# Windowed attention layer followed by top-two expert feed-forward over 1600 tokens

A Trainium2 kernel in raw Bass, and a series of changes to it. Each change is traced through the code, then its result is given.

The kernel runs attention over eight pairs of sequences in a software pipeline unrolled in Python, with the tensor, scalar, vector, GpSimd and sync engines each on its own stream, ordered by semaphores. For each pair the GpSimd engine scatters normalized rows with their token ids into `slots`, a DRAM buffer with one region per expert, and the sync engine appends a tail of pad rows to each region. The expert phase takes tiles of 448 rows: `xin` is loaded, transposed on the tensor engine, split into high and low parts, passed through gate, up and down products, and added into `out` by an indirect DMA. The first tile of expert 0 is assembled early: an `xin` load made before the last two scatters, plus their rows placed by one-hot matmuls. Expert loops run from `first[e]` to `first[e + 1]`, and semaphore counts follow the global tile index t.

## The inputs

The reference program's inputs, by name, type and shape:

~~~text
x: float32 [16, 100, 256]
ctx_1024: float32 [16, 361, 256]
L0_xattn_q_w: float32 [256, 256]
L0_xattn_q_b: float32 [256]
L0_xattn_k_w: float32 [256, 256]
L0_xattn_k_b: float32 [256]
L0_xattn_v_w: float32 [256, 256]
L0_xattn_v_b: float32 [256]
L0_xattn_o_w: float32 [256, 256]
L0_xattn_o_b: float32 [256]
L0_ffn_router_w: float32 [8, 256]
L0_ffn_gate_w: float32 [8, 1024, 256]
L0_ffn_up_w: float32 [8, 1024, 256]
L0_ffn_down_w: float32 [8, 256, 1024]
~~~

## The kernel

This version passes the check below. Parts that the changes do not touch are left out, as marked.

~~~python
from contextlib import ExitStack
import numpy as np
import concourse.bass as bass
from concourse import mybir
F32 = mybir.dt.float32
F32R = mybir.dt.float32r
BF16 = mybir.dt.bfloat16
I32 = mybir.dt.int32
U32 = mybir.dt.uint32
ALU = mybir.AluOpType
ACT = mybir.ActivationFunctionType
AX = mybir.AxisListType
B, S, D = 16, 100, 256
H, DH, WINDOW = 16, 16, 64
E, FF, TOPK = 8, 1024, 2
EPS = 1e-5
TOK = B * S
P = 128
DC = D // P
HC = H // DC
FC = FF // P
NPAIR = B // 2
PT = 2 * S
QH = 4
NQ = 2 * H // QH
GRP = 4
ROWS = 112
TILE = GRP * ROWS
MAXT = -(-TOK // TILE)
REGION = (MAXT + 1) * TILE
RW = D + 1
MAXTILES = TOPK * TOK // TILE + E
NEG = -1e30
WT = DC * FF
WC = WT // 2
WCH = 6
WE = 3 * WT
FIELD = 6
assert MAXTILES < 1 << FIELD
C_ID, C_TRI, C_ONE, C_MASK = 0, 128, 256, 384
C_ROPE = C_MASK + S
C_PAR = C_ROPE + 4 * S
C_EXP = C_PAR + 2
C_BASE = C_EXP + E
C_THR = C_BASE + E
C_LT = C_THR + E * MAXT
C_ALL = C_LT + (E + 1) * E
def shape_constants():
# ... lines 49 to 67 left out
    c[:, C_THR:C_LT] = np.tile(np.where(np.arange(MAXT), TILE * np.arange(MAXT), -1), E)
    c[:, C_LT:C_ALL] = (np.arange(E)[None, :] < np.arange(E + 1)[:, None]).ravel()
    rows = (np.arange(B)[None, :] * S + p[:, None]).astype(np.int32)
    pads = np.zeros((TILE, RW), np.float32)
    pads[:, D:] = (TOK + np.arange(TILE, dtype=np.int32))[:, None].view(np.float32)
    col = np.arange(TILE)
    slot = np.broadcast_to(col % ROWS * GRP + col // ROWS + 1, (S, TILE)).astype(np.float32)
    return c, rows, pads, np.ascontiguousarray(slot)
def build(nc, x, ctxT, wT, bT, brow, rwT, ffw, consts, rownum, padrows, slotno, out):
    ctx = ExitStack()
    with ctx:
        def sb(name, shape, dt=F32):
            return ctx.enter_context(nc.sbuf_tensor(name, shape, dt))
        def bank(name):
            return ctx.enter_context(nc.psum_tensor(name, [P, 512], F32))
        def sem(name):
            return ctx.enter_context(nc.semaphore(name))
        att_ctx = ctx.enter_context(ExitStack())
        def att_sb(name, shape, dt=F32):
            return att_ctx.enter_context(nc.sbuf_tensor(name, shape, dt))
        slots = nc.dram_tensor("slots", (E * REGION, RW), F32, kind="Internal").ap()
        cst = sb("cst", [P, C_ALL])
        rows_sb = sb("rows_sb", [P, B], I32)
        ident = cst[:, C_ID:C_ID + P]
        ident_bf = sb("ident_bf", [P, P], BF16)
        tri_bf = sb("tri_bf", [P, P], BF16)
        ones_bf = sb("ones_bf", [P, P], BF16)
        mask_bf = sb("mask_bf", [P, QH, S], BF16)
        attb = sb("attb", [P, 2, DC])
        biasrow = sb("biasrow", [S, 2, D])
# ... lines 98 to 103 left out
        rstd = sb("rstd", [S, 2])
        negmax = sb("negmax", [S, 4, QH])
        psums = sb("psums", [S, 2, H])
        rden = sb("rden", [S, 2, H])
# ... lines 108 to 110 left out
        rstd2 = sb("rstd2", [S, 2])
        xrow = sb("xrow", [S, 2, 2, RW])
        logits = sb("logits", [S, 2, E])
        top = sb("top", [S, NPAIR, 2, E])
# ... lines 115 to 136 left out
        meanw = sb("meanw", [P, E])
        counti = sb("counti", [1, E], I32)
        over = sb("over", [1, E, MAXT])
        ntile = sb("ntile", [1, E])
        upto = sb("upto", [1, E + 1, E])
        first_f = sb("first_f", [1, E + 1])
        first = sb("first", [1, E + 1], I32)
        plan = sb("plan", [1, E], I32)
        xin = sb("xin", [ROWS, GRP, RW])
        w_raw = sb("w_raw", [P, WE])
        w_hi0 = sb("w_hi0", [P, WE], F32R)
        w_lo0 = sb("w_lo0", [P, WE], F32R)
        slot_sb = att_sb("slot_sb", [S, TILE])
        here = att_sb("here", [S, 2])
        onehot = att_sb("onehot", [S, 2, TILE], F32R)
# ... lines 152 to 163 left out
        v_sb = att_sb("v_sb", [S, 2, 2, D])
        probs = att_sb("probs", [S, 3, QH, S])
        rdenx = att_sb("rdenx", [S, H, DH])
        probsT = att_sb("probsT", [S, 3, QH, S])
        rdenT = att_sb("rdenT", [P, DC, S])
        ev0 = att_sb("ev0", [P, DC, S])
        ev1 = att_sb("ev1", [P, DC, S])
        att = att_sb("att", [P, 2, DC, S])
        xn2T = att_sb("xn2T", [P, 2, DC, S])
        att_ctx.close()
        w_hi = [w_hi0, sb("w_hi1", [P, WE], F32R)]
        w_lo = [w_lo0, sb("w_lo1", [P, WE], F32R)]
        idnext = sb("idnext", [ROWS, GRP], I32)
        idnow = sb("idnow", [ROWS, GRP], I32)
        x_hi = sb("x_hi", [P, DC, TILE], F32R)
        x_lo = sb("x_lo", [P, DC, TILE], F32R)
        act = sb("act", [P, 2, TILE])
        h_sb = sb("h_sb", [P, 2, TILE])
        h_hi = sb("h_hi", [P, FC, TILE], F32R)
        h_lo = sb("h_lo", [P, FC, TILE], F32R)
        y_sb = sb("y_sb", [ROWS, GRP, D])
        b_small = bank("b_small")
        b_proj = bank("b_proj")
        b_o = bank("b_o")
        b_s = [bank(f"b_s{n}") for n in range(3)]
        b_pt = bank("b_pt")
        b_pv = bank("b_pv")
        b_gate = [b_s[0], b_s[1]]
        b_up = [b_s[2], b_pt]
        b_xt = [b_proj, b_pv]
        b_y = [b_o, b_small]
        wq, wk, wv, wo = (attw[:, n] for n in range(4))
        def tiles_of(engine, e):
            mask = (1 << FIELD) - 1
            word = engine.value_load(plan[0:1, bass.ds(e, 1)], min_val=0, max_val=(1 << 2 * FIELD) - 1)
            lo, hi = (engine.snap((word >> n * FIELD) & mask if n else word & mask) for n in range(2))
            return lo, hi, engine.snap((hi - 1) & mask)
        def wpart(w):
            return (w[:, 0:WT].rearrange("p (c f) -> p c f", c=DC),
                    w[:, WT:2 * WT].rearrange("p (c f) -> p c f", c=DC),
                    w[:, 2 * WT:3 * WT].rearrange("p (f d) -> p f d", d=D))
# ... lines 205 to 249 left out
        s_dl = sem("s_dl")
        s_et = sem("s_et")
        s_ch = sem("s_ch")
        s_rk = sem("s_rk")
        s_rkc = sem("s_rkc")
        s_dest = sem("s_dest")
        s_scat = [sem(f"s_scat{i}") for i in range(2)]
        s_pre = sem("s_pre")
        s_slot = sem("s_slot")
        s_early = sem("s_early")
        s_xrh = sem("s_xrh")
        s_xrl = sem("s_xrl")
        s_hot = sem("s_hot")
        s_placed6 = sem("s_placed6")
        s_wpair = sem("s_wpair")
        s_cnt = sem("s_cnt")
        s_wsum = sem("s_wsum")
        s_mean = sem("s_mean")
        s_tail = sem("s_tail")
        s_tails = [sem(f"s_tails{n}_") for n in range(2)]
        s_first = sem("s_first")
        s_raw = [sem(f"s_raw{k}_") for k in range(WCH)]
        s_whi = sem("s_whi")
        s_wlo = sem("s_wlo")
        s_in = sem("s_in")
        s_xt = [sem(f"s_xt{c}") for c in range(DC)]
        s_xhi = sem("s_xhi")
        s_xlo = sem("s_xlo")
        s_id = sem("s_id")
        s_gate = sem("s_gate")
        s_up = sem("s_up")
# ... lines 281 to 290 left out
        def tokens(i):
            return slice(i * PT, (i + 1) * PT)
        @block.sync
        def _(sp):
            def load_rows(n, lo, hi):
                sp.dma_start(ctx_all[:, :, lo * PT:hi * PT], ctxT[:, :, lo * PT:hi * PT]).then_inc(s_ctx[n], 16)
                sp.dma_start(x_all[:, 2 * lo:2 * hi, :], x[2 * lo:2 * hi].rearrange("b s d -> s b d")
                             ).then_inc(s_x[n], 16)
            load_rows(0, 0, 1)
            sp.dma_start(cst[:, :], consts).then_inc(s_cst, 16)
            load_rows(1, 1, 2)
            sp.dma_start(out[TOK:TOK + TILE, :], padrows[:, 0:D]).then_inc(s_pad, 16)
            def key_blocks(i):
                sp.wait_ge(s_krot, i + 1)
                if i >= 2:
                    sp.wait_ge(s_s, NQ * (i - 1))
                for c in range(DC):
                    for h in range(HC):
                        r = slice(h * DH, (h + 1) * DH)
                        sp.dma_start(kblk[r, i % 2, c, h, :],
                                     krot[r, 2 * c:2 * c + 2, :].rearrange("p b s -> p (b s)")
                                     ).then_inc(s_kblk[c], 16)
            def store_x2(i):
                sp.wait_ge(s_x2, i + 1)
                sp.dma_start(out[tokens(i), :].rearrange("(b s) d -> s b d", b=2),
                             x_all[:, 2 * i:2 * i + 2, :]).then_inc(s_out, 16)
            sp.wait_ge(s_zero, 3)
            key_blocks(0)
            load_rows(2, 2, NPAIR)
            for i in pairs:
                if i + 1 < NPAIR:
                    key_blocks(i + 1)
                if i == 1:
                    sp.dma_start(slots[0:TILE, :], padrows).then_inc(s_pre, 16)
                    sp.dma_start(slot_sb[:, :], slotno).then_inc(s_slot, 16)
                if i >= 1:
                    store_x2(i - 1)
            for q in s_scat:
                sp.wait_ge(q, 16 * TOPK * 2 * (NPAIR // 2 - 1))
            sp.dma_start(xin[:, :, :].rearrange("p g w -> p (g w)"),
                         slots[0:TILE, :].rearrange("(p g) w -> p (g w)", g=GRP)).then_inc(s_early, 16)
            store_x2(NPAIR - 1)
            def write_tail(e):
                n = sp.value_load(counti[0:1, e:e + 1], min_val=0, max_val=TOK)
                row = nc.s_assert_within(n + e * REGION, 0, E * REGION - TILE)
                sp.dma_start(slots[bass.ds(row, TILE), :].rearrange("(p g) w -> p (g w)", g=GRP),
                             padrows.rearrange("(p g) w -> p (g w)", g=GRP)).then_inc(s_tails[e % 2], 16)
            sp.wait_ge(s_tail, 1)
            write_tail(0)
            write_tail(1)
            sp.wait_ge(s_first, 1)
            for e in range(E):
                lo = sp.value_load(first[0:1, e:e + 1], min_val=0, max_val=MAXTILES)
                hi = sp.value_load(first[0:1, e + 1:e + 2], min_val=0, max_val=MAXTILES)
                if e == 0:
                    for q in s_scat:
                        sp.wait_ge(q, 16 * TOPK * 2 * (NPAIR // 2))
                    sp.wait_ge(s_xt[DC - 1], 2)
                sp.wait_ge(s_tails[e % 2], 16 * (e // 2 + 1))
                with sp.Fori(lo, hi) as t:
                    sp.wait_ge(s_xt[DC - 1], t + 1)
                    sp.wait_ge(s_id, t + 1)
                    row = nc.s_assert_within(e * REGION + (t - lo) * TILE, 0, E * REGION - TILE)
                    sp.dma_start(xin[:, :, :].rearrange("p g w -> p (g w)"),
                                 slots[bass.ds(row, TILE), :].rearrange("(p g) w -> p (g w)", g=GRP)
                                 ).then_inc(s_in, 16)
                if e + 2 < E:
                    write_tail(e + 2)
            total = sp.value_load(first[0:1, E:E + 1], min_val=1, max_val=MAXTILES)
            taken = sp.to_reg(total + 1)
            sp.wait_ge(s_xt[DC - 1], taken)
            sp.wait_ge(s_id, taken)
            sp.dma_start(xin[:, :, :].rearrange("p g w -> p (g w)"),
                         slots[0:TILE, :].rearrange("(p g) w -> p (g w)", g=GRP)).then_inc(s_in, 16)
            added = sp.to_reg(16 * GRP * total)
            sp.wait_ge(s_pad, 16)
            sp.wait_ge(s_out, 16 * NPAIR)
            sp.wait_ge(s_add, added)
        @block.tensor
        def _(pe):
            def quad(n):
                return n // (H // QH), n % (H // QH)
            def scores(i, n):
                N = NQ * i + n
                b, s = quad(n)
                c = s * QH // HC
                h = s * QH % HC
                if n == 0:
                    pe.wait_ge(s_qrot, i + 1)
                if n in (0, HC // QH):
                    pe.wait_ge(s_kblk[c], 16 * HC * (i + 1))
                if N >= 3:
                    pe.wait_ge(s_p, N - 2)
                o = b_s[N % 3][0:S, 0:QH * S]
                pe.matmul(o, ident_bf[0:S, 0:S], mask_bf[0:S].rearrange("p h s -> p (h s)"),
                          start=True, stop=False)
                pe.matmul(o, qrot[:, i % 2, 2 * c + b, :],
                          kblk[:, i % 2, c, h:h + QH, b * S:(b + 1) * S],
                          start=False, stop=True).then_inc(s_s, 1)
            def probs_transpose(N):
                pe.wait_ge(s_p, N + 1)
                if N:
                    pe.wait_ge(s_pTc, N)
                for h in range(QH):
                    m = pe.transpose(b_pt[0:S, h * S:(h + 1) * S], probs[:, N % 3, h, :], ident[0:S, 0:S])
                m.then_inc(s_pT, 1)
            def values(N):
                i, n = divmod(N, NQ)
                b, s = quad(n)
                c = s * QH // HC
                pe.wait_ge(s_pTc, N + 1)
                if n == 0:
                    pe.wait_ge(s_vc, i + 1)
                if s == 0 and 2 * i + b:
                    pe.wait_ge(s_att, 2 * i + b)
                for g in range(QH // 2):
                    j = (s * QH % HC) // 2 + g
                    m = pe.matmul(b_pv[32 * j:32 * j + 32, c * PT:(c + 1) * PT],
                                  v_sb[:, i % 2, b, c * P + 32 * j:c * P + 32 * j + 32],
                                  probsT[:, N % 3, 2 * g:2 * g + 2, :],
                                  start=True, stop=True)
                m.then_inc(s_pv, 1)
            def xn_transpose(i):
# ... lines 414 to 425 left out
            def small_free():
                if last_small:
                    pe.wait_ge(*last_small[0])
            def small_use(s, v):
                last_small[:] = [(s, v)]
            def project(i, w, rhs, done):
                for c in range(DC):
                    for k in range(DC):
                        m = pe.matmul(b_proj[:, c * PT:(c + 1) * PT], w[:, k, c * P:(c + 1) * P], rhs(k),
                                      start=(k == 0), stop=(k == DC - 1))
                m.then_inc(done, 1)
# ... lines 437 to 443 left out
            def q_project(i):
                if i == 0:
                    pe.wait_ge(s_w, 16 * 5)
                pe.wait_ge(s_xnTc, i + 1)
                pe.wait_ge(s_kc, i + 1)
                project(i, wq, lambda k: xnT[:, k, :], s_q)
# ... lines 450 to 457 left out
            def den_transpose(r):
                pe.wait_ge(s_rx, r + 1)
                small_free()
                for c in range(DC):
                    m = pe.transpose(b_small[:, c * S:(c + 1) * S],
                                     rdenx[:, c * HC:(c + 1) * HC, :].rearrange("p h d -> p (h d)"),
                                     ident[0:S, 0:S])
                m.then_inc(s_rT, 1)
                small_use(s_rTc, r + 1)
            def o_project(r):
                i, b = divmod(r, 2)
                pe.wait_ge(s_att, r + 1)
                if b == 0 and i:
                    pe.wait_ge(s_x2, i)
                for k in range(DC):
                    m = pe.matmul(b_o[0:S, b * D:(b + 1) * D], att[:, b, k, :], wo[:, k, :],
                                  start=(k == 0), stop=(k == DC - 1))
                m.then_inc(s_o, 1)
            def x2_transpose(i):
                pe.wait_ge(s_xr, i + 1)
                small_free()
                for b in range(2):
                    for c in range(DC):
                        m = pe.transpose(b_small[:, (2 * b + c) * S:(2 * b + c + 1) * S],
                                         xrow[:, i % 2, b, c * P:(c + 1) * P], ident[0:S, 0:S])
                m.then_inc(s_x2T, 1)
                small_use(s_x2Tc, i + 1)
            def route_logits(i):
                pe.wait_ge(s_x2Tc, i + 1)
                small_free()
                for b in range(2):
                    for c in range(DC):
                        m = pe.matmul(b_small[0:S, b * E:(b + 1) * E], xn2T[:, b, c, :], rw_sb[:, c, :],
                                      start=(c == 0), stop=(c == DC - 1))
                m.then_inc(s_lg, 1)
                small_use(s_lgc, i + 1)
            def ranks(i):
                pe.wait_ge(s_ch, i + 1)
                small_free()
                o = b_small[0:S, 0:2 * E]
                pe.matmul(o, tri_bf[0:S, 0:S], chosen[:, :, :].rearrange("p b e -> p (b e)"),
                          start=True, stop=False)
                pe.matmul(o, ones_bf[0:S, 0:S], before[:, 0:2, :].rearrange("p b e -> p (b e)"),
                          start=False, stop=True).then_inc(s_rk, 1)
                small_use(s_rkc, i + 1)
            def warm(count):
                for _ in range(count):
                    pe.matmul(b_s[0][0:S, 0:QH * S], ident_bf[0:S, 0:S], mask_bf[0:S].rearrange("p h s -> p (h s)"),
                              start=True, stop=True)
            def early_tile():
                pe.wait_ge(s_early, 16)
                for c in range(DC):
                    for g in range(GRP):
                        pe.matmul(b_xt[c][:, g * ROWS:(g + 1) * ROWS], xin[:, g, c * P:(c + 1) * P],
                                  ident[0:ROWS, 0:ROWS], is_transpose=True, start=(g == 0), stop=False,
                                  skip_group_check=True)
            def late_rows(i):
                last = i == NPAIR - 1
                pe.wait_ge(s_xrl, i - NPAIR + 3)
                for b in range(2):
                    pe.wait_ge(s_hot, 2 * (i - NPAIR + 2) + b + 1)
                    for c in range(DC):
                        for rows in (xr_hi, xr_lo):
                            m = pe.matmul(b_xt[c][:, 0:TILE], rows[:, i % 2, b, c * P:(c + 1) * P], onehot[:, b, :],
                                          start=False, stop=(last and b == 1 and rows is xr_lo),
                                          skip_group_check=True)
                        if last and b == 1:
                            m.then_inc(s_xt[c], 1)
                if not last:
                    m.then_inc(s_placed6, 1)
            for i in range(-1, NPAIR + 2):
                cur, nxt, prv, old = 0 <= i < NPAIR, i + 1 < NPAIR, 0 <= i - 1 < NPAIR, 0 <= i - 2
                for n in range(NQ):
                    N = NQ * i + n
                    for m in ((N - 4,) if n % 4 == 0 else (N - 3,) if n % 4 == 2 else ()):
                        if 0 <= m < NQ * NPAIR:
                            values(m)
                    if cur:
                        scores(i, n)
                    if n == 5 and i == NPAIR:
                        warm(5)
                        early_tile()
                        warm(3)
                    if n == 5 and 0 <= i - 2 < NPAIR:
                        ranks(i - 2)
                    if n == 2 and prv:
                        den_transpose(2 * i - 1)
                    if n == 0 and i == NPAIR + 1:
                        warm(3)
                    if n == 0 and 0 <= i - 2 < NPAIR:
                        x2_transpose(i - 2)
                    if n == 0 and i == NPAIR + 1:
                        warm(2)
                    if n == 3 and nxt:
                        q_project(i + 1)
                    if 0 <= N - 2 < NQ * NPAIR:
                        probs_transpose(N - 2)
                    if n == 6 and cur:
                        den_transpose(2 * i)
                    if n == 0 and prv:
                        o_project(2 * i - 2)
                    if n == 6 and nxt:
                        v_project(i + 1)
                    if n == (0 if i < 0 else 1) and nxt:
                        k_project(i + 1)
                    if n == 1 and nxt:
                        xn_transpose(i + 1)
                    if n == 3 and prv:
                        o_project(2 * i - 1)
                    if n % 4 in (0, 1) and 0 <= N - 3 < NQ * NPAIR:
                        values(N - 3)
                    if n == 2 and i == NPAIR:
                        warm(2)
                    if n == 2 and 0 <= i - 2 < NPAIR:
                        route_logits(i - 2)
                    if n == 2 and i == NPAIR:
                        warm(1)
                    if n == 2 and i == NPAIR + 1:
                        late_rows(NPAIR - 2)
            pe.wait_ge(s_ch, NPAIR)
            small_free()
            pe.matmul(b_small[:, 0:E], ones_bf[0:S, :], before[:, 2, :],
                      start=True, stop=True).then_inc(s_cnt, 1)
            warm(4)
            late_rows(NPAIR - 1)
            pe.wait_ge(s_wpair, NPAIR)
            pe.matmul(b_o[:, 0:E], cst[0:S, C_ONE:C_ONE + P], wacc[:, :],
                      start=True, stop=True).then_inc(s_wsum, 1)
            def tile_transpose(t):
                pe.wait_ge(s_in, 16 * (t + 1))
                for c in range(DC):
                    for g in range(GRP):
                        m = pe.transpose(b_xt[c][:, g * ROWS:(g + 1) * ROWS], xin[:, g, c * P:(c + 1) * P],
                                         ident[0:ROWS, 0:ROWS])
                    m.then_inc(s_xt[c], 1)
            def hidden(par, t, f):
                cols = slice(f * P, (f + 1) * P)
                for which, banks, done in ((0, b_gate, s_gate), (1, b_up, s_up)):
# ... lines 596 to 603 left out
                    m.then_inc(done, 1)
            def project_down(par, t, f, groups=range(GRP)):
                pe.wait_ge(s_hlo, FC * t + f + 1)
                if f == 0:
                    pe.wait_ge(s_y, 2 * t + 2)
                wh, wl = wpart(w_hi[par])[2], wpart(w_lo[par])[2]
                for g in groups:
                    o = b_y[g // 2][0:ROWS, g % 2 * D:(g % 2 + 1) * D]
                    for k, (left, right) in enumerate(((h_hi, wh), (h_hi, wl), (h_lo, wh))):
                        m = pe.matmul(o, left[:, f, g * ROWS:(g + 1) * ROWS], right[:, f, :],
                                      start=(f == 0 and k == 0 and g % 2 == 0), stop=(f == FC - 1 and k == 2),
                                      skip_group_check=True)
                    if f == FC - 1 and g % 2:
                        m.then_inc(s_down, 1)
            def block(t, par, last):
# ... lines 619 to 625 left out
                        project_down(par, t, f - 3)
                for f in range(FC - 3, FC - 1):
                    project_down(par, t, f, range(3))
                project_down(par, t, FC - 1, range(2))
                for f in range(FC - 3, FC - 1):
                    project_down(par, t, f, (3,))
                project_down(par, t, FC - 1, range(2, GRP))
                if last:
                    tile_transpose(t + 1)
            warm(4)
            pe.wait_ge(s_first, 1)
            for e in range(E):
                lo, hi, _ = tiles_of(pe, e)
                pe.wait_ge(s_wlo, WCH * (e + 1))
                with pe.Fori(lo, hi) as t:
                    block(t, e % 2, e == E - 1)
        @block.scalar
        def _(act_e):
            a = act_e
# ... lines 645 to 660 left out
            def den_copy(r):
                a.wait_ge(s_rT, r + 1)
                if r >= 1:
                    a.wait_ge(s_att, r)
                nc.scalar.copy(rdenT[:, :, :].rearrange("p c s -> p (c s)"),
                               b_small[:, 0:DC * S]).then_inc(s_rTc, 1)
            def xn_copy(i):
                a.wait_ge(s_xnT, i + 1)
                if i >= 1:
                    a.wait_ge(s_q, i)
                nc.scalar.copy(xnT[:, :, :].rearrange("p c t -> p (c t)"),
                               b_small[:, 0:DC * PT]).then_inc(s_xnTc, 1)
            def x2_copy(i):
                a.wait_ge(s_x2T, i + 1)
                if i >= 1:
                    a.wait_ge(s_lg, i)
                nc.scalar.copy(xn2T[:, :, :, :].rearrange("p b c s -> p (b c s)"),
                               b_small[:, 0:DC * PT]).then_inc(s_x2Tc, 1)
            def top_exponentials(i):
                a.wait_ge(s_dl, i + 1)
                if i >= 2:
                    a.wait_ge(s_wpair, i - 1)
                nc.scalar.activation(etop[:, i % 2], delta[:, i % 2], ACT.Exp).then_inc(s_et, 1)
            def rows_high(i):
                a.wait_ge(s_xr, i + 1)
                nc.scalar.copy(xr_hi[:, i % 2], xrow[:, i % 2, :, 0:D]).then_inc(s_xrh, 1)
            def weights_high(e, par, k):
                a.wait_ge(s_raw[k], 16 * (e + 2))
                cols = slice(k * WC, (k + 1) * WC)
                nc.scalar.copy(w_hi[1 - par][:, cols], w_raw[:, cols]).then_inc(s_whi, 1)
            a.wait_ge(s_wk, 32)
            for i in range(-1, NPAIR + 2):
                cur, nxt, prv = 0 <= i < NPAIR, i + 1 < NPAIR, 0 <= i - 1 < NPAIR
                for n in range(NQ):
                    N = NQ * i + n
# ... lines 696 to 699 left out
                    if 0 <= N - 2 < NQ * NPAIR:
                        M = N - 2
# ... lines 702 to 704 left out
                        nc.scalar.copy(probsT[:, M % 3].rearrange("p h s -> p (h s)"),
                                       b_pt[0:S, 0:QH * S]).then_inc(s_pTc, 1)
                    if n == 5 and 0 <= i - 2 < NPAIR:
                        top_exponentials(i - 2)
# ... lines 709 to 718 left out
                    if cur:
# ... lines 720 to 723 left out
                        if n % 4 == 0 and r >= 2:
                            a.wait_ge(s_rx, r - 1)
                        for h in range(QH):
                            k = n % 4 * QH + h
                            m = nc.scalar.activation(probs[:, N % 3, h, :], b_s[N % 3][0:S, h * S:(h + 1) * S],
                                                     ACT.Exp, bias=negmax[:, N % 4, h:h + 1],
                                                     accum_out=psums[:, r % 2, k:k + 1])
# ... lines 731 to 739 left out
            def x_high(t):
                for c in range(DC):
                    a.wait_ge(s_xt[c], t + 1 + c)
                    nc.scalar.copy(x_hi[:, c, :], b_xt[c][:, 0:TILE]).then_inc(s_xhi, 1)
            def silu(t, f):
                a.wait_ge(s_gate, FC * t + f + 1)
                nc.scalar.activation(act[:, f % 2, :], b_gate[f % 2][:, 0:TILE], ACT.Silu).then_inc(s_act, 1)
            def hidden_high(t, f):
                a.wait_ge(s_h, FC * t + f + 1)
                nc.scalar.copy(h_hi[:, f, :], h_sb[:, f % 2, :]).then_inc(s_hhi, 1)
            def reload(e, k):
                a.wait_ge(s_wlo, WCH * (e + 1) + k + 1)
                a.dma_start(w_raw[:, k * WC:(k + 1) * WC],
                            ffw[e + 2][:, k * WC:(k + 1) * WC]).then_inc(s_raw[k], 16)
            def take_output(t, e):
                a.wait_ge(s_idnow, t + 1)
                a.wait_ge(s_mean, 1)
                for n in range(GRP // 2):
                    a.wait_ge(s_down, 2 * t + n + 1)
                    nc.scalar.activation(y_sb[:, 2 * n:2 * n + 2, :].rearrange("p g d -> p (g d)"),
                                         b_y[n][0:ROWS, :], ACT.Copy, scale=meanw[0:ROWS, e:e + 1]
                                         ).then_inc(s_y, 1)
            def step(t, e, par, split, again):
# ... lines 763 to 775 left out
            def expert(e, par, again):
                lo, hi, end = tiles_of(a, e)
                step(lo, e, par, True, again)
                with a.If(end - lo), a.Fori(lo + 1, hi) as t:
                    step(t, e, par, False, False)
            def last_expert(e, par):
                lo, hi, _ = tiles_of(a, e)
                with a.Fori(lo, hi) as t:
                    step(t, e, par, False, False)
# ... lines 785 to 793 left out
        def _(v):
            V = nc.vector
            links = [0]
            def link(ins):
                links[0] += 1
                ins.then_inc(dve, 1)
                v.wait_ge(dve, links[0])
            def bc(ap, shape):
                return ap.to_broadcast(shape)
# ... lines 803 to 811 left out
            def xn_stats(i):
                v.wait_ge(s_x[min(i, 2)], 16)
                norm_stats(x_all[:, 2 * i:2 * i + 2, :], stats, mv, s_var)
# ... lines 815 to 830 left out
            def k_rotate(i):
                if i:
                    for q in s_kblk:
                        v.wait_ge(q, 16 * HC * i)
                rotate(i, 1, s_kc, krot[:, :, :], s_krot)
            def q_rotate(i):
                if i >= 2:
                    v.wait_ge(s_s, NQ * (i - 1))
                rotate(i, 0, s_qc, qrot[:, i % 2], s_qrot)
            def v_write(i):
                v.wait_ge(s_v, i + 1)
                if i >= 2:
                    v.wait_ge(s_pv, NQ * (i - 1))
                V.tensor_tensor(v_sb[:, i % 2], b_proj[0:S, 0:2 * D].rearrange("p (b d) -> p b d", b=2),
                                bc(biasrow[:, 0:1, :], [S, 2, D]), ALU.add).then_inc(s_vc, 1)
            def den(r):
                v.wait_ge(s_p, 4 * r + 4)
                link(V.reciprocal(rden[:, r % 2, :], psums[:, r % 2, :]))
                if r:
                    v.wait_ge(s_rT, r)
                V.tensor_copy(rdenx[:, :, :], bc(rden[:, r % 2, :].unsqueeze(2), [S, H, DH])).then_inc(s_rx, 1)
# ... lines 852 to 900 left out
            def choose_counts(i):
                m = sel[:, i]
                link(V.tensor_tensor(chosen[:, :, :], m[:, 0:2, :], m[:, 2:4, :], ALU.add))
                link(V.tensor_tensor(before[:, 1, :], before[:, 0, :], chosen[:, 0, :], ALU.add))
                V.tensor_tensor(before[:, 2, :], before[:, 1, :], chosen[:, 1, :], ALU.add).then_inc(s_ch, 1)
            def places(i):
                v.wait_ge(s_rk, i + 1)
                V.tensor_tensor(place[:, :, :], b_small[0:S, 0:2 * E].rearrange("p (b e) -> p b e", b=2),
                                bc(cst[0:S, C_BASE:C_BASE + E].unsqueeze(1), [S, 2, E]), ALU.add
                                ).then_inc(s_rkc, 1)
                v.wait_ge(s_rkc, i + 1)
# ... lines 912 to 920 left out
            def rows_low(i):
                v.wait_ge(s_xrh, i - NPAIR + 3)
                V.tensor_tensor(xr_lo[:, i % 2], xrow[:, i % 2, :, 0:D], xr_hi[:, i % 2], ALU.subtract
                                ).then_inc(s_xrl, 1)
            def hot_columns(i):
                link(V.scalar_tensor_tensor(out=here[:, :], in0=place[:, :, 0], scalar=1.0, in1=chosen[:, :, 0],
                                            op0=ALU.add, op1=ALU.mult))
                if i == NPAIR - 2:
                    v.wait_ge(s_slot, 16)
                else:
                    v.wait_ge(s_placed6, 1)
                for b in range(2):
                    V.tensor_tensor(onehot[:, b, :], slot_sb[:, :], bc(here[:, b:b + 1], [S, TILE]), ALU.is_equal
                                    ).then_inc(s_hot, 1)
            def top_differences(i):
                if i >= 2:
                    v.wait_ge(s_et, i - 1)
                V.tensor_tensor(delta[:, i % 2].rearrange("p k b -> p b k"), top[:, i, :, 0:TOPK],
                                bc(top[:, i, :, 0:1], [S, 2, TOPK]), ALU.subtract).then_inc(s_dl, 1)
            def weights_low(e, par, k):
                v.wait_ge(s_whi, WCH * (e + 1) + k + 1)
                cols = slice(k * WC, (k + 1) * WC)
                V.tensor_tensor(w_lo[1 - par][:, cols], w_raw[:, cols], w_hi[1 - par][:, cols],
                                ALU.subtract).then_inc(s_wlo, 1)
            for n, free in enumerate((s_xt[DC - 1], s_id, s_y, s_y)):
                V.memset(credit[:, n:n + 1], 0.0).then_inc(free, 1)
            xn_stats(0)
            v.wait_ge(s_cst, 16)
            V.tensor_copy(ident_bf[:, :], cst[:, C_ID:C_ID + P]).then_inc(s_setup, 1)
            V.tensor_copy(tri_bf[:, :], cst[:, C_TRI:C_TRI + P]).then_inc(s_setup, 1)
            V.tensor_copy(ones_bf[:, :], cst[:, C_ONE:C_ONE + P]).then_inc(s_setup, 1)
            V.tensor_copy(mask_bf[:, :, :],
                          bc(cst[:, C_MASK:C_MASK + S].unsqueeze(1), [P, QH, S])).then_inc(s_setup, 1)
            for i in range(-1, NPAIR + 2):
                cur, nxt, prv, old = 0 <= i < NPAIR, i + 1 < NPAIR, 0 <= i - 1 < NPAIR, 0 <= i - 2
                for n in range(NQ):
                    N = NQ * i + n
                    if n == 3 and 0 <= i - 2 < NPAIR:
                        choose_masks(i - 2)
                    if cur:
# ... lines 961 to 963 left out
                        V.tensor_reduce(negmax[:, N % 4, :],
                                        b_s[N % 3][0:S, 0:QH * S].rearrange("p (h s) -> p h s", h=QH),
                                        AX.X, ALU.max, negate=True).then_inc(s_max, 1)
                    if n == 0 and nxt:
                        xn_write(i + 1)
# ... lines 969 to 1019 left out
            link(V.tensor_reduce(first_f[:, :], upto[:, :, :], AX.X, ALU.add))
            V.scalar_tensor_tensor(out=plan[:, :], in0=first_f[:, 1:E + 1], scalar=float(1 << FIELD),
                                   in1=first_f[:, 0:E], op0=ALU.mult, op1=ALU.add)
            V.tensor_copy(first[:, :], first_f[:, :]).then_inc(s_first, 1)
            V.tensor_copy(counti[:, :], cnt[0:1, :]).then_inc(s_tail, 1)
            def x_low(t):
                for c in range(DC):
                    v.wait_ge(s_xhi, DC * t + c + 1)
                    V.tensor_tensor(x_lo[:, c, :], b_xt[c][:, 0:TILE], x_hi[:, c, :], ALU.subtract).then_inc(s_xlo, 1)
            def take_ids(t):
                v.wait_ge(s_in, 16 * (t + 1))
                V.tensor_copy(idnext[:, :], xin[:, :, D:RW].rearrange("p g w -> p (g w)").bitcast(I32)
                              ).then_inc(s_id, 1)
            def gated(t, f):
                v.wait_ge(s_up, FC * t + f + 1)
                v.wait_ge(s_act, FC * t + f + 1)
                V.tensor_tensor(h_sb[:, f % 2, :], b_up[f % 2][:, 0:TILE], act[:, f % 2, :], ALU.mult).then_inc(s_h, 1)
            def hidden_low(t, f):
                v.wait_ge(s_hhi, FC * t + f + 1)
                V.tensor_tensor(h_lo[:, f, :], h_sb[:, f % 2, :], h_hi[:, f, :], ALU.subtract).then_inc(s_hlo, 1)
            def step(t, e, par, split):
                for f in range(FC):
                    gated(t, f)
                    hidden_low(t, f)
                    if split and f < WCH:
                        weights_low(e, par, f)
                    if e == 0 and split and f == FC - 5:
                        take_ids(0)
                    if f == FC - 2:
                        v.wait_ge(s_idnow, t + 1)
                        take_ids(t + 1)
                x_low(t + 1)
            def expert(e, par):
                lo, hi, end = tiles_of(v, e)
                step(lo, e, par, True)
                with v.If(end - lo), v.Fori(lo + 1, hi) as t:
                    step(t, e, par, False)
            def last_expert(e, par):
                lo, hi, _ = tiles_of(v, e)
                with v.Fori(lo, hi) as t:
                    step(t, e, par, False)
            x_low(0)
# ... lines 1062 to 1070 left out
        def _(g):
            G = nc.gpsimd
# ... lines 1073 to 1084 left out
            def pool_link(ins):
                ins.then_inc(pool_self, 1)
                ps[0] += 1
                g.wait_ge(pool_self, ps[0])
# ... lines 1089 to 1101 left out
                    G.tensor_tensor(wacc[:, :], wacc[:, :], whalf[:, 1, :], ALU.add).then_inc(s_wpair, 1)
                else:
                    G.tensor_tensor(wacc[:, :], whalf[:, 0, :], whalf[:, 1, :], ALU.add).then_inc(s_wpair, 1)
                g.wait_ge(s_wpair, i + 1)
            def scatter(i, columns=range(TOPK * 2)):
                g.wait_ge(s_dest, i + 1)
                if i == 0:
                    g.wait_ge(s_pre, 16)
                if i == NPAIR - 2:
                    g.wait_ge(s_early, 16)
                for c in columns:
                    G.indirect_dma_start(slots, bass.IndirectOffsetOnAxis(desti[:, i % 2, c:c + 1], 0),
                                         xrow[:, i % 2, c % 2, :], None).then_inc(s_scat[i % 2], 16)
            g.wait_ge(s_zero, 3)
            for i in range(-1, NPAIR + 2):
                if i + 1 < NPAIR:
                    if i == -1:
                        inverse_deviation(0, s_var, mv, ve, rstd, s_rstd, s_xn)
                    g.wait_ge(s_xn, i + 2)
# ... lines 1121 to 1140 left out
            total = g.value_load(first[0:1, E:E + 1], min_val=1, max_val=MAXTILES)
            with g.Fori(0, total) as t:
                taken, added = g.to_reg(t + 2), g.to_reg(16 * GRP * (t + 1))
                copied, halves = g.to_reg(t + 1), [g.to_reg(2 * t + 3 + n) for n in range(2)]
                g.wait_ge(s_first, 1)
                g.wait_ge(s_id, taken)
                G.tensor_copy(idnow[:, :], idnext[:, :]).then_inc(s_idnow, 1)
                g.wait_ge(s_first, 1)
                g.wait_ge(s_idnow, copied)
                for n in range(GRP):
                    if n % 2 == 0:
                        g.wait_ge(s_first, 1)
                        g.wait_ge(s_y, halves[n // 2])
                    G.indirect_dma_start(out, bass.IndirectOffsetOnAxis(idnow[:, n:n + 1], 0), y_sb[:, n, :], None,
                                         bounds_check=TOK + TILE - 1, oob_is_err=True,
                                         compute_op=ALU.add).then_inc(s_add, 16)
                g.wait_ge(s_first, 1)
                g.wait_ge(s_add, added)
def kernel(**inputs):
    import concourse.bacc as _bacc
    from concourse.bass_utils import run_bass_kernel_spmd as _run
    def arr(n):
        return np.asarray(inputs[n])
    def chunks(w):
        t = np.swapaxes(w, -1, -2)
        t = t.reshape(t.shape[:-2] + (t.shape[-2] // P, P, t.shape[-1]))
        return np.ascontiguousarray(np.swapaxes(t, -3, -2))
# ... lines 1168 to 1173 left out
    ffw = np.concatenate([chunks(arr(f"L0_ffn_{n}_w")).reshape(E, P, -1) for n in ("gate", "up", "down")], -1)
    consts, rownum, padrows, slotno = shape_constants()
    host = {"x": x, "ctxT": ctxT, "wT": wT, "bT": np.ascontiguousarray(bT), "brow": brow, "rwT": rwT,
            "ffw": ffw, "consts": consts, "rownum": rownum, "padrows": padrows,
            "slotno": slotno}
    nc = _bacc.Bacc("TRN2", target_bir_lowering=False, num_devices=1)
    args = [nc.dram_tensor(f"in_{k}", a.shape, mybir.dt.from_np(a.dtype), kind="ExternalInput").ap()
            for k, a in host.items()]
    out = nc.dram_tensor("out_0", (TOK + TILE, D), F32, kind="ExternalOutput").ap()
# ... lines 1183 to 1186 left out
~~~

## The check

Each version is built for the chip and then run in the instruction-level simulator with its race detector on. The run must end, and the outputs must be finite and agree with the reference within bounds. A version can fail by a data race (a PSUM bank conflict among them), a semaphore race, a deadlock, NaN or inf, wrong values, a read of memory that it has not written, or a refusal by the build. The simulator fills memory that was never written with NaN and refuses most reads of bytes that still belong to an earlier tile.

## Change 1, to the kernel above

~~~diff
--- before.py
+++ after.py
@@ -500,10 +500,6 @@
                 pe.matmul(o, ones_bf[0:S, 0:S], before[:, 0:2, :].rearrange("p b e -> p (b e)"),
                           start=False, stop=True).then_inc(s_rk, 1)
                 small_use(s_rkc, i + 1)
-            def warm(count):
-                for _ in range(count):
-                    pe.matmul(b_s[0][0:S, 0:QH * S], ident_bf[0:S, 0:S], mask_bf[0:S].rearrange("p h s -> p (h s)"),
-                              start=True, stop=True)
             def early_tile():
                 pe.wait_ge(s_early, 16)
                 for c in range(DC):
@@ -535,19 +531,13 @@
                     if cur:
                         scores(i, n)
                     if n == 5 and i == NPAIR:
-                        warm(5)
                         early_tile()
-                        warm(3)
                     if n == 5 and 0 <= i - 2 < NPAIR:
                         ranks(i - 2)
                     if n == 2 and prv:
                         den_transpose(2 * i - 1)
-                    if n == 0 and i == NPAIR + 1:
-                        warm(3)
                     if n == 0 and 0 <= i - 2 < NPAIR:
                         x2_transpose(i - 2)
-                    if n == 0 and i == NPAIR + 1:
-                        warm(2)
                     if n == 3 and nxt:
                         q_project(i + 1)
                     if 0 <= N - 2 < NQ * NPAIR:
@@ -566,19 +556,14 @@
                         o_project(2 * i - 1)
                     if n % 4 in (0, 1) and 0 <= N - 3 < NQ * NPAIR:
                         values(N - 3)
-                    if n == 2 and i == NPAIR:
-                        warm(2)
                     if n == 2 and 0 <= i - 2 < NPAIR:
                         route_logits(i - 2)
-                    if n == 2 and i == NPAIR:
-                        warm(1)
                     if n == 2 and i == NPAIR + 1:
                         late_rows(NPAIR - 2)
             pe.wait_ge(s_ch, NPAIR)
             small_free()
             pe.matmul(b_small[:, 0:E], ones_bf[0:S, :], before[:, 2, :],
                       start=True, stop=True).then_inc(s_cnt, 1)
-            warm(4)
             late_rows(NPAIR - 1)
             pe.wait_ge(s_wpair, NPAIR)
             pe.matmul(b_o[:, 0:E], cst[0:S, C_ONE:C_ONE + P], wacc[:, :],
@@ -632,7 +617,6 @@
                 project_down(par, t, FC - 1, range(2, GRP))
                 if last:
                     tile_transpose(t + 1)
-            warm(4)
             pe.wait_ge(s_first, 1)
             for e in range(E):
                 lo, hi, _ = tiles_of(pe, e)
~~~

The change deletes the helper `warm` and all its calls, so the tensor engine no longer issues the repeated mask matmuls into `b_s[0]`. Two things are to be checked: whether no later instruction relies on the data or the order that `warm` gave in `b_s[0]`, and whether the first `hidden` matmuls into `b_gate[0]` open their own group after the last softmax read of that bank.

The deleted calls are 24 matmuls with `start=True, stop=True`, without a wait or a `then_inc`, so no semaphore count changes. The last `scores` call on `b_s[0]` is N = 63; the earliest `warm` stood at N = 66. The exponentials and the `tensor_reduce` read `b_s[N % 3]` only under `if cur`, so up to N = 63. No instruction read or waited for the warm results.

At N = 65 PE still runs `probs_transpose(63)`, whose `pe.wait_ge(s_p, N + 1)` needs 64. `scores` relies on the same count to reuse a bank, so every `hidden` matmul comes behind the last softmax read. The mask matmul of `scores` has the same output columns and `start=True` as `warm` had, so the written bits that `hidden` meets are unchanged; only the data differ. `block(t, 0, False)` is emitted alike for experts 0, 2, 4 and 6, and from expert 2 on `b_gate[0]` holds old gate sums. Those same first matmuls overwrite them in the passing kernel, so stale scores are overwritten too.

Verdict: it passes the check.

Result: the version passed the check.

## Change 2, on top of change 1

~~~diff
--- before.py
+++ after.py
@@ -173,6 +173,7 @@
         att_ctx.close()
         w_hi = [w_hi0, sb("w_hi1", [P, WE], F32R)]
         w_lo = [w_lo0, sb("w_lo1", [P, WE], F32R)]
+        ids0 = sb("ids0", [ROWS, GRP, 2])
         idnext = sb("idnext", [ROWS, GRP], I32)
         idnow = sb("idnow", [ROWS, GRP], I32)
         x_hi = sb("x_hi", [P, DC, TILE], F32R)
@@ -256,7 +257,7 @@
         s_scat = [sem(f"s_scat{i}") for i in range(2)]
         s_pre = sem("s_pre")
         s_slot = sem("s_slot")
-        s_early = sem("s_early")
+        s_ids = sem("s_ids")
         s_xrh = sem("s_xrh")
         s_xrl = sem("s_xrl")
         s_hot = sem("s_hot")
@@ -266,7 +267,7 @@
         s_wsum = sem("s_wsum")
         s_mean = sem("s_mean")
         s_tail = sem("s_tail")
-        s_tails = [sem(f"s_tails{n}_") for n in range(2)]
+        s_tails = sem("s_tails")
         s_first = sem("s_first")
         s_raw = [sem(f"s_raw{k}_") for k in range(WCH)]
         s_whi = sem("s_whi")
@@ -328,13 +329,13 @@
             for q in s_scat:
                 sp.wait_ge(q, 16 * TOPK * 2 * (NPAIR // 2 - 1))
             sp.dma_start(xin[:, :, :].rearrange("p g w -> p (g w)"),
-                         slots[0:TILE, :].rearrange("(p g) w -> p (g w)", g=GRP)).then_inc(s_early, 16)
+                         slots[0:TILE, :].rearrange("(p g) w -> p (g w)", g=GRP)).then_inc(s_in, 16)
             store_x2(NPAIR - 1)
             def write_tail(e):
                 n = sp.value_load(counti[0:1, e:e + 1], min_val=0, max_val=TOK)
                 row = nc.s_assert_within(n + e * REGION, 0, E * REGION - TILE)
                 sp.dma_start(slots[bass.ds(row, TILE), :].rearrange("(p g) w -> p (g w)", g=GRP),
-                             padrows.rearrange("(p g) w -> p (g w)", g=GRP)).then_inc(s_tails[e % 2], 16)
+                             padrows.rearrange("(p g) w -> p (g w)", g=GRP)).then_inc(s_tails, 16)
             sp.wait_ge(s_tail, 1)
             write_tail(0)
             write_tail(1)
@@ -345,9 +346,11 @@
                 if e == 0:
                     for q in s_scat:
                         sp.wait_ge(q, 16 * TOPK * 2 * (NPAIR // 2))
-                    sp.wait_ge(s_xt[DC - 1], 2)
-                sp.wait_ge(s_tails[e % 2], 16 * (e // 2 + 1))
-                with sp.Fori(lo, hi) as t:
+                sp.wait_ge(s_tails, 16 * (e + 1))
+                if e == 0:
+                    sp.dma_start(ids0[:, :, :], slots[0:TILE, D - 1:RW].rearrange("(p g) w -> p g w", g=GRP)
+                                 ).then_inc(s_ids, 16)
+                with sp.Fori(lo + (e == 0), hi) as t:
                     sp.wait_ge(s_xt[DC - 1], t + 1)
                     sp.wait_ge(s_id, t + 1)
                     row = nc.s_assert_within(e * REGION + (t - lo) * TILE, 0, E * REGION - TILE)
@@ -501,7 +504,7 @@
                           start=False, stop=True).then_inc(s_rk, 1)
                 small_use(s_rkc, i + 1)
             def early_tile():
-                pe.wait_ge(s_early, 16)
+                pe.wait_ge(s_in, 16)
                 for c in range(DC):
                     for g in range(GRP):
                         pe.matmul(b_xt[c][:, g * ROWS:(g + 1) * ROWS], xin[:, g, c * P:(c + 1) * P],
@@ -1010,6 +1013,9 @@
                 for c in range(DC):
                     v.wait_ge(s_xhi, DC * t + c + 1)
                     V.tensor_tensor(x_lo[:, c, :], b_xt[c][:, 0:TILE], x_hi[:, c, :], ALU.subtract).then_inc(s_xlo, 1)
+            def first_ids():
+                v.wait_ge(s_ids, 16)
+                V.tensor_copy(idnext[:, :], ids0[:, :, 1:2].rearrange("p g w -> p (g w)").bitcast(I32)).then_inc(s_id, 1)
             def take_ids(t):
                 v.wait_ge(s_in, 16 * (t + 1))
                 V.tensor_copy(idnext[:, :], xin[:, :, D:RW].rearrange("p g w -> p (g w)").bitcast(I32)
@@ -1028,7 +1034,7 @@
                     if split and f < WCH:
                         weights_low(e, par, f)
                     if e == 0 and split and f == FC - 5:
-                        take_ids(0)
+                        first_ids()
                     if f == FC - 2:
                         v.wait_ge(s_idnow, t + 1)
                         take_ids(t + 1)
@@ -1092,7 +1098,7 @@
                 if i == 0:
                     g.wait_ge(s_pre, 16)
                 if i == NPAIR - 2:
-                    g.wait_ge(s_early, 16)
+                    g.wait_ge(s_in, 16)
                 for c in columns:
                     G.indirect_dma_start(slots, bass.IndirectOffsetOnAxis(desti[:, i % 2, c:c + 1], 0),
                                          xrow[:, i % 2, c % 2, :], None).then_inc(s_scat[i % 2], 16)
~~~

The change counts the early `xin` load on `s_in`, reads the first tile's ids through a new buffer `ids0`, and merges the two `s_tails` semaphores into one. Two things are to be checked: whether `s_in` counts match the tile index in `take_ids` and `tile_transpose`, and whether `s_tails` at `16 * (e + 1)` proves that `write_tail(e)` has landed with `write_tail(e + 1)` in flight.

The early `xin` load adds the first 16 to `s_in`. `first_ids` replaces `take_ids(0)`, so the next waits in `take_ids` and `tile_transpose` are for 32, which the load at t = 1 brings. That holds only while the loop runs for real tiles. With one tile for expert 0 the range is 1 to 1, and SP lacks the `If(end - lo)` that ACT and DVE put before `Fori(lo + 1, hi)`. This is a second fault, but SP reaches the `s_tails` wait before that loop.

`write_tail(0)` and `write_tail(1)` are issued with no wait between them on the other's landing, and each adds 16 to `s_tails`. At e = 0 SP runs `sp.wait_ge(s_tails, 16 * (e + 1))`, a wait for 16. Each write has 112 outer rows and spreads over 16 engines that each post one. The Trainium skill's page "DMA: Bandwidth & Descriptors" says that a later transfer's early completions can fill such a count: eight from each write make 16. The wait does not prove that `write_tail(0)` landed, on the chip as in the check.

Verdict: it fails with a semaphore race.

Result: the version failed with a semaphore race.

~~~text
SemaphoreRace: SP (I-277) waits for semaphore $170 s_tails >= 16, which can be met by SP (I-238) (incremented it to 16) and also by SP (I-254) (incremented it to 32): on hardware the wait may pass after either.
~~~

## Change 3, on top of change 1

~~~diff
--- before.py
+++ after.py
@@ -173,6 +173,7 @@
         att_ctx.close()
         w_hi = [w_hi0, sb("w_hi1", [P, WE], F32R)]
         w_lo = [w_lo0, sb("w_lo1", [P, WE], F32R)]
+        ids0 = sb("ids0", [ROWS, GRP, 2])
         idnext = sb("idnext", [ROWS, GRP], I32)
         idnow = sb("idnow", [ROWS, GRP], I32)
         x_hi = sb("x_hi", [P, DC, TILE], F32R)
@@ -256,7 +257,7 @@
         s_scat = [sem(f"s_scat{i}") for i in range(2)]
         s_pre = sem("s_pre")
         s_slot = sem("s_slot")
-        s_early = sem("s_early")
+        s_ids = sem("s_ids")
         s_xrh = sem("s_xrh")
         s_xrl = sem("s_xrl")
         s_hot = sem("s_hot")
@@ -328,7 +329,7 @@
             for q in s_scat:
                 sp.wait_ge(q, 16 * TOPK * 2 * (NPAIR // 2 - 1))
             sp.dma_start(xin[:, :, :].rearrange("p g w -> p (g w)"),
-                         slots[0:TILE, :].rearrange("(p g) w -> p (g w)", g=GRP)).then_inc(s_early, 16)
+                         slots[0:TILE, :].rearrange("(p g) w -> p (g w)", g=GRP)).then_inc(s_in, 16)
             store_x2(NPAIR - 1)
             def write_tail(e):
                 n = sp.value_load(counti[0:1, e:e + 1], min_val=0, max_val=TOK)
@@ -345,9 +346,11 @@
                 if e == 0:
                     for q in s_scat:
                         sp.wait_ge(q, 16 * TOPK * 2 * (NPAIR // 2))
-                    sp.wait_ge(s_xt[DC - 1], 2)
                 sp.wait_ge(s_tails[e % 2], 16 * (e // 2 + 1))
-                with sp.Fori(lo, hi) as t:
+                if e == 0:
+                    sp.dma_start(ids0[:, :, :], slots[0:TILE, D - 1:RW].rearrange("(p g) w -> p g w", g=GRP)
+                                 ).then_inc(s_ids, 16)
+                with sp.Fori(lo + (e == 0), hi) as t:
                     sp.wait_ge(s_xt[DC - 1], t + 1)
                     sp.wait_ge(s_id, t + 1)
                     row = nc.s_assert_within(e * REGION + (t - lo) * TILE, 0, E * REGION - TILE)
@@ -501,7 +504,7 @@
                           start=False, stop=True).then_inc(s_rk, 1)
                 small_use(s_rkc, i + 1)
             def early_tile():
-                pe.wait_ge(s_early, 16)
+                pe.wait_ge(s_in, 16)
                 for c in range(DC):
                     for g in range(GRP):
                         pe.matmul(b_xt[c][:, g * ROWS:(g + 1) * ROWS], xin[:, g, c * P:(c + 1) * P],
@@ -1010,6 +1013,9 @@
                 for c in range(DC):
                     v.wait_ge(s_xhi, DC * t + c + 1)
                     V.tensor_tensor(x_lo[:, c, :], b_xt[c][:, 0:TILE], x_hi[:, c, :], ALU.subtract).then_inc(s_xlo, 1)
+            def first_ids():
+                v.wait_ge(s_ids, 16)
+                V.tensor_copy(idnext[:, :], ids0[:, :, 1:2].rearrange("p g w -> p (g w)").bitcast(I32)).then_inc(s_id, 1)
             def take_ids(t):
                 v.wait_ge(s_in, 16 * (t + 1))
                 V.tensor_copy(idnext[:, :], xin[:, :, D:RW].rearrange("p g w -> p (g w)").bitcast(I32)
@@ -1028,7 +1034,7 @@
                     if split and f < WCH:
                         weights_low(e, par, f)
                     if e == 0 and split and f == FC - 5:
-                        take_ids(0)
+                        first_ids()
                     if f == FC - 2:
                         v.wait_ge(s_idnow, t + 1)
                         take_ids(t + 1)
@@ -1092,7 +1098,7 @@
                 if i == 0:
                     g.wait_ge(s_pre, 16)
                 if i == NPAIR - 2:
-                    g.wait_ge(s_early, 16)
+                    g.wait_ge(s_in, 16)
                 for c in columns:
                     G.indirect_dma_start(slots, bass.IndirectOffsetOnAxis(desti[:, i % 2, c:c + 1], 0),
                                          xrow[:, i % 2, c % 2, :], None).then_inc(s_scat[i % 2], 16)
~~~

The change counts the early `xin` load on `s_in` as the first tile's load and fetches that tile's ids separately into a new buffer `ids0`. Two things are to be checked: whether the `ids0` load is ordered after the scatters, the tail of expert 0 and earlier users of its bytes, and whether `s_in` counts match the tile index with the loop starting at `lo + (e == 0)`.

Before the `ids0` load SP waits for both `s_scat` semaphores at 16 * 2 * 2 * 4 = 256, which covers all eight scatters, and for `s_tails[0]` at 16, which only `write_tail(0)` has raised by then. The read of `slots` rows 0 to 447 is ordered. Which attention bytes `ids0` reuses does not decide the outcome.

`s_in` stands at 16 for tile 0, and t = 1 should bring 32. Expert 0's loop now runs from 1 to `first[1]`. The `C_THR` thresholds start at -1, so every expert has a tile and `Fori(lo, hi)` was never empty. ACT and DVE guard `Fori(lo + 1, hi)` with `If(end - lo)`, which is needed only if a `Fori` enters its body even on an empty range; SP has no guard.

The mean load is 3200 / 8 = 400 rows; at such a load expert 0 has one tile and the range is 1 to 1. The body runs with t = 1 and loads rows 448 to 895. Scattered rows and tail end at n + 447, so the rows from n + 448 were never written and hold NaN. `s_in` is also one load ahead.

Verdict: it produces NaN or inf.

Result: the version produced NaN or inf.

~~~text
NonfiniteError: slots has 19018 nan elements, 16.517857142857142%
~~~

## Change 4, on top of change 1

~~~diff
--- before.py
+++ after.py
@@ -317,12 +317,11 @@
             sp.wait_ge(s_zero, 3)
             key_blocks(0)
             load_rows(2, 2, NPAIR)
+            sp.dma_start(slots[0:TILE, :], padrows).then_inc(s_pre, 16)
+            sp.dma_start(slot_sb[:, :], slotno).then_inc(s_slot, 16)
             for i in pairs:
                 if i + 1 < NPAIR:
                     key_blocks(i + 1)
-                if i == 1:
-                    sp.dma_start(slots[0:TILE, :], padrows).then_inc(s_pre, 16)
-                    sp.dma_start(slot_sb[:, :], slotno).then_inc(s_slot, 16)
                 if i >= 1:
                     store_x2(i - 1)
             for q in s_scat:
~~~

The change moves the DMAs that fill `slots[0:TILE, :]` with `padrows` and load `slot_sb` from the `i == 1` step to just before the loop over pairs. Two things are to be checked: whether the bytes of `slot_sb` have no other live use from the earlier load until `hot_columns` reads them, and whether the `padrows` write still lands before any `scatter` writes those rows.

`slot_sb` is allocated through `att_sb`, beside the other attention buffers, so none of those shares its bytes. Only tensors made after `att_ctx.close()` can, such as `w_hi1`. They serve the expert phase: `w_hi[1 - par]` is filled while expert 0 runs, and `x_high` waits on `s_xt`. The move lengthens the life of `slot_sb` only at its front, back to pair 0, when none of these is in use. `hot_columns` waits for `s_slot` at 16, and this one DMA is what raises it.

`padrows` is a kernel input, so its copy needs no producer. It alone raises `s_pre`, by 16, and `scatter` runs `g.wait_ge(s_pre, 16)` at i = 0 before its first indirect DMA. Later scatters are issued behind that wait on the same stream. The early `xin` load follows through `s_scat` at 192. Neither moved DMA has a wait in front that needs `s_pre` or `s_slot`, so issuing them sooner closes no circle.

Verdict: it passes the check.

Result: the version passed the check.

## Change 5, on top of change 1

~~~diff
--- before.py
+++ after.py
@@ -1092,7 +1092,7 @@
                 if i == 0:
                     g.wait_ge(s_pre, 16)
                 if i == NPAIR - 2:
-                    g.wait_ge(s_early, 16)
+                    g.wait_ge(s_in, 16)
                 for c in columns:
                     G.indirect_dma_start(slots, bass.IndirectOffsetOnAxis(desti[:, i % 2, c:c + 1], 0),
                                          xrow[:, i % 2, c % 2, :], None).then_inc(s_scat[i % 2], 16)
~~~

The change makes `scatter(NPAIR - 2)` wait for 16 on `s_in` instead of `s_early`, while the early load of `xin` still increments `s_early`. Two things are to be checked: whether a count of 16 on `s_in` proves that the early load has finished reading `slots`, and whether `s_in` can reach 16 without needing the `s_scat` increments of the scatters held behind it.

The early load ends in `.then_inc(s_early, 16)` and leaves `s_in` at 0. `s_in` is raised only by the load inside `with sp.Fori(lo, hi) as t:` and by the one after all experts. The first of these waits for `s_xt[DC - 1]` at 2, which PE raises in `late_rows(NPAIR - 1)`, after `early_tile` has waited for `s_early`. So a 16 on `s_in` would prove the early read finished, but it comes from a much later point of SP's stream.

Each scatter issues four DMAs of 16, or 64, on `s_scat[i % 2]`. Pairs 0, 2 and 4 bring `s_scat[0]` to 192, and pairs 1, 3 and 5 bring `s_scat[1]` there, which is enough for the early load. At e = 0 SP then runs `sp.wait_ge(q, 16 * TOPK * 2 * (NPAIR // 2))`, needing 256, ahead of the expert loop. The missing 64 on `s_scat[0]` belong to `scatter(6)`.

`scatter(6)` sits behind `g.wait_ge(s_in, 16)`. GpSimd needs SP's first loop load, and SP needs GpSimd's four DMAs before it can issue that load. Neither stream can move.

Verdict: it deadlocks.

Result: the version deadlocked.

~~~text
DeadlockException: Deadlock detected!
simulate(): machine quiescent with 13 timeline(s) still parked — deadlock:
  Core 0: PL waits for SP, SP waits for PL.
  The program has branches, so an instruction said to be still to come may never run.
  Core 0: PL is stuck at I-9321 (RegisterMove, just before kernel.py:1097): s_in (Sem181) is 0 and must be >= 16. SP I-298 (DMACopy, kernel.py:354) would add 16, but comes 9 instructions after I-276, where SP is stuck; 8 more instructions would add to it.
  Core 0: SP is stuck at I-276 (EventSemaphore, just after kernel.py:344): s_scat0 (Sem156) is 192 and must be >= 256. PL I-9322 (DMACopy, kernel.py:1097) would add 16, but comes 1 instruction after I-9321, where PL is stuck; 3 more instructions would add to it.
[cut]
~~~
